# A change to a kernel

A Trainium2 kernel in raw Bass. Each change is traced through the code before it is run; then its result is given, and at the end why.

## The inputs

The reference program's inputs, by name, type and shape:

~~~text
x: float32 [2, 64, 64, 256]
L0_conv_Wq: float32 [256, 256]
L0_conv_Wk: float32 [256, 256]
L0_conv_Wv1: float32 [256, 256]
L0_conv_Wv2: float32 [256, 256]
L0_conv_Wo: float32 [256, 256]
L0_conv_ln_agg_g: float32 [256]
L0_conv_ln_agg_b: float32 [256]
L0_conv_W1: float32 [256, 512]
L0_conv_b1: float32 [512]
L0_conv_W2: float32 [512, 256]
L0_conv_b2: float32 [256]
L0_conv_ln_out_g: float32 [256]
L0_conv_ln_out_b: float32 [256]
L1_conv_mh_in_w: float32 [1160, 256]
L1_conv_mh_conv_w: float32 [640, 1, 4]
L1_conv_mh_conv_b: float32 [640]
L1_conv_mh_dt_bias: float32 [8]
L1_conv_mh_A_log: float32 [8]
L1_conv_mh_D: float32 [8]
L1_conv_mh_norm_w: float32 [512]
L1_conv_mh_out_w: float32 [256, 512]
L1_conv_mv_in_w: float32 [1160, 256]
L1_conv_mv_conv_w: float32 [640, 1, 4]
L1_conv_mv_conv_b: float32 [640]
L1_conv_mv_dt_bias: float32 [8]
L1_conv_mv_A_log: float32 [8]
L1_conv_mv_D: float32 [8]
L1_conv_mv_norm_w: float32 [512]
L1_conv_mv_out_w: float32 [256, 512]
L1_conv_fc_w: float32 [256, 1024]
L1_conv_fc_b: float32 [256]
~~~

## The kernel

This version passes the check below. Parts that the changes do not touch are left out, as marked.

~~~python
from contextlib import ExitStack
import concourse.bass as bass
from concourse import mybir
F32 = mybir.dt.float32
F32R = mybir.dt.float32r
ALU = mybir.AluOpType
ACT = mybir.ActivationFunctionType
AX_X = mybir.AxisListType.X
P = 128
BANK = 512
B, N, E = 2, 64, 256
H = 8
DK = E // H
PAIRS = H // 2
TOK = B * N * N
KT = E // P
# ... lines 17 to 19 left out
STRIP_D = DK // (2 * STRIPS)
# ... lines 21 to 23 left out
DI = 2 * E
DS = 64
NH = 8
HD = DI // NH
CT = DI // P
TAPS = 4
XB0 = DI
DT0 = DI + DI + 2 * DS
DPROJ = DT0 + NH
L = 64
CHUNK = 512
TT = CHUNK // P
SEQS = CHUNK // L
NCHUNK = TOK // CHUNK
A_LOG_MAX = 80.0
def need(eng, sem, value):
    if isinstance(value, int) and value <= 0:
        return
    eng.wait_ge(sem, value)
def need_apart(eng, passed, *waits):
    for sem, value in waits:
        need(eng, sem, value)
    eng.sem_inc(passed, 1)
class FirstV:
# ... lines 48 to 54 left out
    def load(sp, tile, src, pr, b, done):
        for h2 in range(2):
            sp.dma_start(tile[h2 * N:(h2 + 1) * N, :, :],
                         src[bass.ds(pr, 1), b, h2].rearrange("o l i d -> (o l) i d")).then_inc(done, 16)
# ... lines 59 to 61 left out
    def sb(self, name, shape, dt=F32):
        return self.ctx.enter_context(self.nc.sbuf_tensor(f"{self.tag}_{name}", shape, dt))
    def banks(self, n=8):
        return [self.ctx.enter_context(self.nc.psum_tensor(f"{self.tag}_bank{i}", [P, BANK], F32)) for i in range(n)]
    def sem(self, name):
        return self.nc.alloc_semaphore(name=f"{self.tag}_{name}")
class Chain:
    def __init__(self, eng, sem, base=0):
        self.eng, self.sem, self.base, self.n = eng, sem, base, 0
    def mark(self, ins):
        self.n += 1
        ins.then_inc(self.sem, 1)
# ... lines 74 to 77 left out
    def link(self, ins):
        self.mark(ins)
# ... lines 80 to 85 left out
def block_projections(nc, x, W, qk_dram, v_dram):
    STEPS = TOK // CHUNK
    with ExitStack() as ctx:
        t_ = Tools(nc, ctx, "prj")
        sb, sem = t_.sb, t_.sem
# ... lines 91 to 93 left out
        wqk = sb("wqk", [P, 2, KT, E])
        wv = sb("wv", [P, KT, 2, E])
        wqk_ = {n: sb(f"wqk_{n}", [P, 2, KT, E], F32R) for n in ("hi", "lo")}
        wv_ = {n: sb(f"wv_{n}", [P, KT, 2 * E], F32R) for n in ("hi", "lo")}
        xin = [sb(f"xin{u}", [P, TT, E]) for u in range(2)]
        xT = {n: [sb(f"xT{u}_{n}", [P, KT, CHUNK], F32R) for u in range(2)] for n in ("hi", "lo")}
# ... lines 100 to 149 left out
        TERMS = [(k, xn, wn) for k in range(KT) for xn, wn in SPLIT]
        @block.tensor
        def _(pe):
            def turn(t, u):
                pe.wait_ge(x_loaded[u], (t // 2) * 16 + 16)
                need(pe, xT_lo_ready, 2 * t)
                for k in range(KT):
# ... lines 157 to 183 left out
        def evacuate(eng, copy, mine):
            by_qk, by_v = ((qk_by_act, v_by_act), (qk_by_dve, v_by_dve))[mine]
            def copy_xT(t, u):
                need(eng, v_done, TT * (t - 1))
                for k in range(KT):
# ... lines 189 to 206 left out
            if mine == 1:
                for n, (src, loaded, parts) in enumerate(((wqk[:, :, :, :], qk_w_loaded, wqk_),
# ... lines 209 to 212 left out
                    copy(hi, src).then_inc(w_split, 1)
                    eng.wait_ge(w_split, 2 * n + 1)
                    eng.tensor_tensor(lo, src, hi, ALU.subtract).then_inc(w_split, 1)
# ... lines 216 to 221 left out
        def _(act):
            evacuate(act, lambda o, i: act.activation(o, i, ACT.Copy), 0)
# ... lines 224 to 226 left out
def block_softmax(nc, qk_dram, att, first):
# ... lines 228 to 232 left out
    with ExitStack() as ctx:
        t_ = Tools(nc, ctx, "smx")
        sb, sem = t_.sb, t_.sem
# ... lines 236 to 256 left out
        def _(sp):
            def load(pr):
# ... lines 259 to 262 left out
                for c in range(N // KL):
                    need(sp, scored, pr * NB + (c - 1) * (KL // LB))
                    for b in range(B):
                        for h2 in range(2):
                            lo = (2 * b + h2) * DK
                            src = qk_dram[E + pr * 64 + h2 * DK:E + pr * 64 + (h2 + 1) * DK,
                                          b * N * N + c * KL * N:b * N * N + (c + 1) * KL * N]
                            sp.dma_start(kb[c % 2][lo:lo + DK, :, h2, :], src.rearrange("p (l j) -> p l j", l=KL))\
# ... lines 271 to 278 left out
        def _(pool):
# ... lines 280 to 282 left out
            for pr in range(PAIRS):
                pool.wait_ge(inverted, pr * 2 + 1)
                for half in range(2):
                    v = raws[pr % 2][:, 0, half * HL:(half + 1) * HL, :]
                    pool.tensor_tensor(v, v, rinv[:, 0, :].unsqueeze(1).broadcast_to((P, HL, N)), ALU.mult)\
# ... lines 288 to 320 left out
        def _(act):
            def copy_scores(pr, first, last):
                for g in range(first, last):
# ... lines 324 to 326 left out
                    act.activation(raws[pr % 2][:, :, g * LB:(g + 1) * LB, :],
                                   S_[g % NS][:, :].rearrange("p (l h j) -> p h l j", l=LB, h=2), ACT.Copy)\
                        .then_inc(s_copied, 1)
            def exps(pr, h):
                for half in range(2):
                    act.wait_ge(shifted, pr * 4 + 2 * h + half + 1)
                    v = raws[pr % 2][:, h, half * HL:(half + 1) * HL, :]
                    act.activation(v, v, ACT.Exp, scale=SCALE).then_inc(exped, 1)
            def copy_att(pr):
                for g in range(N // JB):
                    act.wait_ge(turned, pr * (N // JB) + g + 1)
                    act.activation(att[:, pr, :, g * JB:(g + 1) * JB].rearrange("p m j -> p j m"),
                                   T_[g % 4][:, :].rearrange("p (j m) -> p j m", j=JB), ACT.Copy).then_inc(t_copied, 1)
# ... lines 340 to 349 left out
        def _(dve):
            for pr in range(PAIRS):
# ... lines 352 to 361 left out
                for h in range(2):
# ... lines 363 to 365 left out
                    dve.tensor_reduce(rsum[:, h, :], raw[:, h, :, :].rearrange("p l j -> p j l"), AX_X, ALU.add)\
# ... lines 367 to 370 left out
                for half in range(2):
                    v = raw[:, 1, half * HL:(half + 1) * HL, :]
                    dve.tensor_tensor(v, v, rinv[:, 1, :].unsqueeze(1).broadcast_to((P, HL, N)), ALU.mult)\
                        .then_inc(normed[1], 1)
def block_trilinear(nc, first, att, out_dram):
    G = 16
# ... lines 377 to 382 left out
    with ExitStack() as ctx:
        t_ = Tools(nc, ctx, "tri")
        sb, sem = t_.sb, t_.sem
# ... lines 386 to 445 left out
        def multiply(eng, v2_ready, ready, v2, d0, d1):
            def combo(pr, b):
                def body(g, n):
                    eng.wait_ge(v2_ready, pr * 2 + b + 1)
                    for k in range(G):
                        need(eng, i_done, n + k - 3)
                        a = attf[:, bass.ds((n + k) * N, N)]
                        eng.tensor_tensor(av[k % 4][:, d0:d1, :], a.unsqueeze(1).broadcast_to((P, d1 - d0, N)),
                                          v2, ALU.mult).then_inc(ready, 1)
# ... lines 455 to 492 left out
        def _(act):
            act.wait_ge(sel_zeroed, 4)
            def turn_v2(pr, b):
# ... lines 496 to 499 left out
                act.activation(v2sb[:, :, :], turned[:, DD:], ACT.Copy).then_inc(v2_in_sb, 1)
                need(act, av_by_dve, c * N)
                for lo in range(0, DD, BANK // N):
                    hi = min(lo + BANK // N, DD)
                    ins = act.activation(v2d[:, lo:hi], turned[:, lo:hi], ACT.Copy)
                ins.then_inc(v2_in_ps, 1)
            def copy_sums(gi, q):
# ... lines 507 to 510 left out
                act.activation(ost[u][:, :, lo:lo + QI * N], bank[q][:, :].rearrange("p (a t) -> p a t", a=2),
                               ACT.Copy).then_inc(o_copied, 1)
            def combo(pr, b, last=False):
                c = pr * 2 + b
                def body(g, n):
                    gi = c * NG + g
                    act.wait_ge(v1_loaded, c * 32 + 32)
                    for k in range(G):
                        need(act, i_done, n + k - 3)
                        for h2 in range(2):
                            r = slice(h2 * N, (h2 + 1) * N)
                            src = v1[b][r, bass.ds(g * G + k, 1), :].rearrange("p o (g f) -> p (o g) f", f=STRIP_D)
                            lo = h2 * STRIP_D
                            act.activation(sel[k % 4][r, :, lo:lo + (STRIP_D - 1) * (M + 1) + 1:M + 1], src,
                                           ACT.Copy).then_inc(sel_ready, 1)
# ... lines 526 to 541 left out
def pipeline(eng, n, front, back):
    front(0, 0)
    for c in (0, 1):
        front(c + 1, (c + 1) % 2)
        back(c, c % 2)
    with eng.Fori(1, n // 2 - 1) as r:
        for u in range(2):
            front(r * 2 + (u + 1), (u + 1) % 2)
            back(r * 2 + u, u)
    front(n - 1, (n - 1) % 2)
    back(n - 2, n % 2)
    back(n - 1, (n - 1) % 2)
def block_mlp(nc, x, attn_dram, W, x1):
    with ExitStack() as ctx:
        t_ = Tools(nc, ctx, "mlp")
        sb, sem = t_.sb, t_.sem
# ... lines 558 to 560 left out
        wo, w1, w2 = sb("wo", [P, KT, E]), sb("w1", [P, KT, F]), sb("w2", [P, FT, E])
# ... lines 562 to 564 left out
        att = [sb(f"att{u}", [P, KT, CHUNK]) for u in range(2)]
# ... lines 566 to 568 left out
        hT = [sb(f"hT{u}", [P, KT, CHUNK]) for u in range(2)]
# ... lines 570 to 586 left out
        LINKS = (4, 4)
# ... lines 588 to 625 left out
        def _(pe):
            pe.wait_ge(ident_set, 2)
            pe.wait_ge(wo_loaded, 16)
            def times_wo(c, u):
                pe.wait_ge(in_loaded[u], (c // 2) * 32 + 32)
                need(pe, hT_ready, 2 * c)
                for t in range(TT):
                    for k in range(KT):
                        mm = pe.matmul(WO_[t // 2][:, (t % 2) * E:(t % 2 + 1) * E], att[u][:, k, t * P:(t + 1) * P],
                                       wo[:, k, :], start=(k == 0), stop=(k == KT - 1))
                    if t % 2:
                        mm.then_inc(wo_done, 1)
            def turn_h(c, u):
                pe.wait_ge(h_ready, c + 1)
                for k in range(KT):
# ... lines 641 to 643 left out
            def mlp(c, u, turn_next):
                pe.wait_ge(hT_ready, 2 * c + 2)
                for m in range(FT):
                    need(pe, hid_ready, FT * (c - 1) + m + 1)
                    for k in range(KT):
                        mm = pe.matmul(HID_[m][:, :], w1[:, k, m * P:(m + 1) * P], hT[u][:, k, :],
                                       start=(k == 0), stop=(k == KT - 1))
# ... lines 651 to 676 left out
        def _(act):
# ... lines 678 to 682 left out
            def copy_hT(c, u):
                for k in range(KT):
                    act.wait_ge(h_turned, 2 * c + k + 1)
                    act.activation(hT[u][:, k, :], WO_[k][:, :], ACT.Copy).then_inc(hT_ready, 1)
# ... lines 687 to 708 left out
        def _(dve):
# ... lines 710 to 712 left out
            def layer_norm(n, c, chain, v, out, gain, bias, done):
                for t in range(TT):
                    ins = dve.bn_stats(stats[n][:, t, :], v[:, t, :])
                chain.mark(ins)
                need_apart(dve, passed, (f_chain if n == 0 else b_chain, chain.value()))
                for t in range(TT):
                    ins = dve.bn_aggr(mv[n][:, t, :], stats[n][:, t, :])
                ins.then_inc(moments[n], 1)
# ... lines 721 to 723 left out
                for t in range(TT):
                    ins = dve.tensor_scalar(out[:, t, :], v[:, t, :], mv[n][:, t, 0:1], rstd[n][:, t:t + 1],
                                            ALU.subtract, ALU.mult)
                chain.link(ins)
                chain.link(dve.tensor_tensor(out[:, :, :], out[:, :, :], wide(gain), ALU.mult))
                dve.tensor_tensor(out[:, :, :], out[:, :, :], wide(bias), ALU.add).then_inc(done, 1)
            def front(c, u):
                chain = Chain(dve, f_chain, c * LINKS[0])
                dve.wait_ge(in_loaded[u], (c // 2) * 32 + 32)
                need(dve, h_turned, 2 * c - 2)
                for half in range(2):
                    dve.wait_ge(wo_done, 2 * c + half + 1)
                    s = slice(2 * half, 2 * half + 2)
                    dve.tensor_tensor(h[u][:, s, :], WO_[half][:, :].rearrange("p (t e) -> p t e", t=2),
                                      xin[u][:, s, :], ALU.add).then_inc(added, 1)
                dve.wait_ge(added, 2 * c + 2)
                layer_norm(0, c, chain, h[u], h[u], row["g1"], row["be1"], h_ready)
                dve.wait_ge(h_ready, c + 1)
            def back(c, u):
                chain = Chain(dve, b_chain, c * LINKS[1])
                dve.tensor_tensor(hb[u][:, :, :], h[u][:, :, :], wide(row["b2"]), ALU.add).then_inc(b2_added, 1)
                dve.wait_ge(b2_added, c + 1)
                for half in range(2):
                    dve.wait_ge(w2_done, 2 * c + half + 1)
                    s = slice(2 * half, 2 * half + 2)
                    dve.tensor_tensor(hb[u][:, s, :], OUT_[half][:, :].rearrange("p (t e) -> p t e", t=2),
                                      hb[u][:, s, :], ALU.add).then_inc(w2_added, 1)
                dve.wait_ge(w2_added, 2 * c + 2)
                need(dve, o_stored[u], (c // 2) * 16)
                layer_norm(1, c, chain, hb[u], o[u], row["g2"], row["be2"], o_ready)
            pipeline(dve, NCHUNK, front, back)
def block_mamba(nc, W, x1, out, prev, cols):
    with ExitStack() as ctx:
        t_ = Tools(nc, ctx, "mv" if cols else "mh")
        sb, sem = t_.sb, t_.sem
        bank = t_.banks()
        XT_ = bank[0:2]
        PR_ = bank[2:5]
        G_ = bank[5]
        Y0_ = bank[6:8]
        PAIR = SEQS // 2
        ident, ones_blk, ones_blk_r = sb("ident", [P, P]), sb("ones_blk", [P, P]), sb("ones_blk_r", [P, P], F32R)
        diag, diag0 = sb("diag", [P, L]), sb("diag0", [P, L])
        ones = sb("ones", [P, 32])
        pick = sb("pick", [P, 1])
        eps = sb("eps", [P, 1])
        win_hi, win_lo = sb("win_hi", [P, KT, DPROJ], F32R), sb("win_lo", [P, KT, DPROJ], F32R)
        wf = sb("wf", [P, CT, E])
        out_w, fcw = sb("out_w", [P, KT, DI]), sb("fcw", [P, 2 * KT, E])
        cw, cb = sb("cw", [P, CT + 1, TAPS]), sb("cb", [P, CT + 1])
        dskip, normw = sb("dskip", [P, CT]), sb("normw", [P, CT])
        dtb, nega, bias = sb("dtb", [P, NH]), sb("nega", [P, NH]), sb("bias", [P, E])
        xin = [sb(f"xin{u}", [P, TT, E]) for u in range(2)]
# ... lines 777 to 783 stand in the diff
        zs = [sb(f"zs{u}", [P, CT, CHUNK]) for u in range(2)]
        small = {n: sb(n, [P, TT, NH]) for n in ("x_dt", "absx", "e", "u", "iz", "den", "rden", "num", "num2", "lp",
                                                 "dt", "prod", "dA")}
        dtT = sb("dtT", [NH, CHUNK])
        dtT_copied, dt_turned = sem("dtT_copied"), sem("dt_turned")
        dA_split, win_split, x_split = sem("dA_split"), sem("win_split"), sem("x_split")
        lnu = sb("lnu", [P, TT, NH])
        xtok = sb("xtok", [P, PAIR, DI])
        dA_hi, dA_lo = sb("dA_hi", [P, TT, NH], F32R), sb("dA_lo", [P, TT, NH], F32R)
        spread = [sb(f"spread{n}", [P, PAIR, NH, L], F32R) for n in ("hi", "lo")]
        inj = sb("inj", [P, PAIR, NH, L])
# ... lines 795 to 806 stand in the diff
        absx_ready, e_ready, u_ready, ln_ready = sem("absx_ready"), sem("e_ready"), sem("u_ready"), sem("ln_ready")
        dt_chain, prod_ready, dA_ready = sem("dt_chain"), sem("prod_ready"), sem("dA_ready")
        xtok_done, xtok_copied, g_done = sem("xtok_done"), sem("xtok_copied"), sem("g_done")
        spread_ready, inj_ready = sem("spread_ready"), sem("inj_ready")
        da_done, scanned, s_ready = sem("da_done"), sem("scanned"), sem("s_ready")
        y_done, y_read, gated, squared, z_silued = (sem("y_done"), sem("y_read"), sem("gated"), sem("squared"),
                                                    sem("z_silued"))
        ss_done, ss_copied, col_done, col_read, rstd_ready = (sem("ss_done"), sem("ss_copied"), sem("col_done"),
                                                              sem("col_read"), sem("rstd_ready"))
        out_done, out_read, passed = sem("out_done"), sem("out_read"), sem("passed")
        o_stored = [sem(f"o_stored{u}") for u in range(2)]
        pv_loaded = [sem(f"pv_loaded{u}") for u in range(2)] if cols else None
        NCONST = 13 + CT
        NACT = 2 * CT + 1
        PER_IO = 16 if not cols else 4 * 16
        rows = {n: a.rearrange("(c t p) e -> c p t e", t=TT, p=P) for n, a in (("x", x1), ("o", out))}
        grid = {n: a.rearrange("(b h c t q) e -> b q h c t e", b=B, h=N, t=2, q=2)
                for n, a in (("x", x1), ("o", out), ("p", prev if cols else x1))}
        block = ctx.enter_context(nc.Block())
        def stages(eng, step):
            step(-1, 1, False)
            step(0, 0, False)
            step(1, 1, False)
            with eng.Fori(1, NCHUNK // 2 - 1) as r:
                for u in range(2):
                    step(r * 2 + u, u, False)
            step(NCHUNK - 2, 0, False)
            step(NCHUNK - 1, 1, True)
        def is_chunk(c):
            return not (isinstance(c, int) and c >= NCHUNK)
        def started(c):
            return not (isinstance(c, int) and c < 0)
        @block.sync
        def _(sp):
            def move(name, c, tile, to_dram, done):
                if not cols:
                    a, b = tile[:, :, :], rows[name][c]
                    sp.dma_start(*((b, a) if to_dram else (a, b))).then_inc(done, 16)
                    return
                for b in range(B):
                    for q in range(2):
                        a = tile[q * L:(q + 1) * L, 2 * b:2 * b + 2, :]
                        d = grid[name][b, q, :, c]
                        sp.dma_start(*((d, a) if to_dram else (a, d))).then_inc(done, 16)
            def load(c, u):
                need(sp, turned, 2 * c - 2)
                move("x", c, xin[u], False, in_loaded[u])
            def load_prev(c, u):
                if cols:
                    need(sp, out_read, TT * (c - 1))
                    move("p", c, pv[u], False, pv_loaded[u])
            def step(c, u, last):
                if not started(c):
                    return
                if is_chunk(c + 2):
                    load(c + 2, u)
                sp.wait_ge(out_read, TT * c + TT)
                move("o", c, ot[u], True, o_stored[u])
                if is_chunk(c + 2):
                    load_prev(c + 2, u)
            load(0, 0)
            sp.dma_start(win, W["in_wT"].rearrange("(k p) n -> p k n", p=P)).then_inc(win_loaded, 16)
            sp.dma_start(dtb[:, :], W["dt_bias"].partition_broadcast(P)).then_inc(w_loaded, 16)
            sp.dma_start(nega[:, :], W["A_log"].partition_broadcast(P)).then_inc(w_loaded, 16)
            sp.dma_start(cw[:], W["conv_w"]).then_inc(w_loaded, 16)
            sp.dma_start(cb[:], W["conv_b"]).then_inc(w_loaded, 16)
            out_side = [(out_w[:, :, :], W["out_w"].rearrange("(k p) n -> p k n", p=P)),
                        (fcw[:, :, :], W["fc_wT"].rearrange("(k p) n -> p k n", p=P)),
                        (dskip[:, :], W["D"]), (normw[:, :], W["norm_w"])]
            if not cols:
                out_side.append((bias[:, :], W["fc_b"].partition_broadcast(P)))
            for dst, src in out_side:
                sp.dma_start(dst, src).then_inc(out_w_loaded, 16)
            load(1, 1)
            load_prev(0, 0)
            load_prev(1, 1)
            stages(sp, step)
            for u in range(2):
                sp.wait_ge(o_stored[u], NCHUNK // 2 * PER_IO)
        @block.gpsimd
        def _(pool):
            make_identity(pool, ident, const_set)
            pool.memset(ones[:, :], 1.0).then_inc(const_set, 1)
            pool.memset(pick[:, :], 0.0).then_inc(const_set, 1)
            pool.memset(eps[:, :], EPS).then_inc(const_set, 1)
            pool.memset(ones_blk[:, :], 0.0).then_inc(const_set, 1)
            pool.wait_ge(const_set, 6)
            for m in range(CT):
                pool.memset(pick[m * 32:m * 32 + 1, :], 1.0).then_inc(const_set, 1)
            pool.wait_ge(const_set, 6 + CT)
            for q in range(2):
                r = slice(q * L, (q + 1) * L)
                pool.memset(ones_blk[r, r], 1.0).then_inc(const_set, 1)
                pool.tensor_copy(diag[r, :], ident[r, r]).then_inc(const_set, 1)
                pool.tensor_copy(diag0[r, :], ident[r, r]).then_inc(const_set, 1)
            pool.wait_ge(const_set, 12 + CT)
# ... lines 903 to 910 stand in the diff
            def A(c):
                need_apart(pool, passed, (dA_ready, c + 1), (spread_ready, 2 * PAIR * c))
                pool.tensor_copy(dA_hi[:, :, :], small["dA"][:, :, :]).then_inc(dA_split, 1)
                pool.wait_ge(dA_split, 2 * c + 1)
                pool.tensor_tensor(dA_lo[:, :, :], small["dA"][:, :, :], dA_hi[:, :, :], ALU.subtract)\
                    .then_inc(dA_split, 1)
                pool.wait_ge(dA_split, 2 * c + 2)
                for p in range(PAIR):
                    need(pool, da_done, PAIR * (c - 1) + p + 1)
                    for part, dA in zip(spread, (dA_hi, dA_lo)):
                        pool.tensor_tensor(part[:, p], diag0[:, :].unsqueeze(1).broadcast_to((P, NH, L)),
                                           dA[:, p, :].unsqueeze(2).broadcast_to((P, NH, L)), ALU.mult)\
                            .then_inc(spread_ready, 1)
                    need(pool, scanned, PAIR * (c - 1) + p + 1)
                    pool.tensor_tensor(inj[:, p], diag[:, :].unsqueeze(1).broadcast_to((P, NH, L)),
                                       small["dt"][:, p, :].unsqueeze(2).broadcast_to((P, NH, L)), ALU.mult)\
                        .then_inc(inj_ready, 1)
            stages(pool, step)
        @block.tensor
        def _(pe):
            pe.wait_ge(const_set, NCONST + 1)
            def fold():
                pe.wait_ge(fc_summed, 1)
                for m in range(CT):
                    for k in range(KT):
                        mm = pe.matmul(Y0_[m // 2][:, (m % 2) * E:(m % 2 + 1) * E], out_w[:, k, m * P:(m + 1) * P],
                                       fcw[:, k, :], start=(k == 0), stop=(k == KT - 1))
                mm.then_inc(folded, 1)
                pe.wait_ge(wf_ready, CT)
            def products_of_b_c(c, u):
                need_apart(pe, passed, (silued, 6 * c + 6), (col_read, c))
                for s in range(SEQS):
                    mm = pe.matmul(G_[(s % 2) * L:(s % 2 + 1) * L, (s // 2) * L:(s // 2 + 1) * L],
                                   bc[u][:, 0, s * L:(s + 1) * L], bc[u][:, 1, s * L:(s + 1) * L],
                                   start=True, stop=True)
                mm.then_inc(g_done, 1)
            def spread_decay(c, p):
                if p == 0:
                    pe.wait_ge(proj_by_act, NACT * (c + 1))
                elif p == 3:
                    pe.wait_ge(scanned, PAIR * c + 1)
                pe.wait_ge(spread_ready, 2 * (PAIR * c + p + 1))
                for n in range(2):
                    mm = pe.matmul(PR_[(p + 1) % 3][:, :], ones_blk_r[:, :], spread[n][:, p].rearrange("p h t -> p (h t)"),
                                   start=(n == 0), stop=(n == 1))
                mm.then_inc(da_done, 1)
            def turn_x(c, u):
                pe.wait_ge(silued, 6 * c + CT)
                for p in range(PAIR):
                    if p < 2 and is_chunk(c + 1):
                        pe.wait_ge(x_split, 2 * (c + 1) + p + 1)
                    elif p < 2:
                        pe.wait_ge(y_read, 4 * (c - 1) + p + 3)
                    else:
                        pe.wait_ge(xtok_copied, PAIR * c + p - 1)
                    for m in range(CT):
                        mm = pe.transpose(XT_[p % 2][:, m * P:(m + 1) * P], xc[u][:, m, p * P:(p + 1) * P],
                                          ident[:, :])
                    mm.then_inc(xtok_done, 1)
            def sum_squares(c):
                pe.wait_ge(squared, 2 * c + 2)
                for m in range(CT):
                    mm = pe.matmul(G_[m * 32:(m + 1) * 32, :], ones[:, :], sq[:, m, :], start=True, stop=True)
                mm.then_inc(ss_done, 1)
            def project(c, t):
                for m in range(CT):
                    mm = pe.matmul(Y0_[t // 2][:, (t % 2) * E:(t % 2 + 1) * E], y[:, m, t * P:(t + 1) * P],
                                   wf[:, m, :], start=(m == 0), stop=(m == CT - 1))
                if t % 2:
                    mm.then_inc(out_done, 1)
            def columns(c):
                pe.wait_ge(ss_copied, c + 1)
                for t in range(TT):
                    mm = pe.matmul(G_[:, t:t + 1], ssr[:, t * P:(t + 1) * P], pick[:, :], start=True, stop=True)
                mm.then_inc(col_done, 1)
            def turn_x1(c, u):
                pe.wait_ge(in_loaded[u], (c // 2) * PER_IO + PER_IO)
                for k in range(KT):
                    need(pe, y_read, 4 * (c - 2) + 3 + k)
                    for t in range(TT):
                        mm = pe.transpose(XT_[k][:, t * P:(t + 1) * P], xin[u][:, t, k * P:(k + 1) * P], ident[:, :])
                    mm.then_inc(turned, 1)
            def in_proj(c, j):
                if j == 0:
                    pe.wait_ge(x_split, 2 * c + 2)
                if j < 2:
# ... lines 997 to 1003 stand in the diff
                if j == 0:
                    for i, (k, x, w) in enumerate(terms):
                        mm = pe.matmul(PR_[0][0:NH, :], w[:, k, DT0:DPROJ], x[:, k, :],
                                       start=(i == 0), stop=(i == len(terms) - 1))
                else:
                    col = XB0 + (j - 1) * P if j <= CT + 1 else (j - CT - 2) * P
                    for i, (k, x, w) in enumerate(terms):
                        mm = pe.matmul(PR_[j % 3][:, :], w[:, k, col:col + P], x[:, k, :],
                                       start=(i == 0), stop=(i == len(terms) - 1))
                mm.then_inc(proj_done, 1)
            def turn_dt(c):
                need_apart(pe, passed, (dtT_copied, c + 1))
                for t in range(TT):
                    mm = pe.transpose(PR_[0][:, t * NH:(t + 1) * NH], dtT[:, t * P:(t + 1) * P], ident[0:NH, 0:NH])
                mm.then_inc(dt_turned, 1)
            def y_products(c, half, q):
                if half == 0 and q == 0:
                    pe.wait_ge(xtok_copied, PAIR * c + PAIR)
                    pe.wait_ge(s_ready, PAIR * c + PAIR)
                if half == 0:
                    need_apart(pe, passed, (out_read, TT * (c - 1) + 2 * q + 2))
                r = slice(q * L, (q + 1) * L)
                for hp in range(2):
                    for p in range(PAIR):
                        for h2 in range(2):
                            h = 4 * half + 2 * hp + h2
                            col = (hp * PAIR + p) * L
                            mm = pe.matmul((Y0_, XT_)[half][q][h2 * HD:(h2 + 1) * HD, col:col + L],
                                           xtok[r, p, h * HD:(h + 1) * HD], S[r, p, h, :],
                                           start=True, stop=True)
                mm.then_inc(y_done, 1)
            def step(c, u, last):
                for j in range(2 * CT + 2):
                    if not last:
                        in_proj(c + 1, j)
                    if not last and j == 1:
                        turn_dt(c + 1)
                    if started(c) and 2 <= j < 6:
                        y_products(c, (j - 2) // 2, j % 2)
                if started(c):
                    sum_squares(c)
                if is_chunk(c + 2):
                    turn_x1(c + 2, u)
                if started(c):
                    project(c, 0)
                    columns(c)
                    for t in range(1, TT):
                        project(c, t)
                if not last:
                    turn_x(c + 1, 1 - u)
                    products_of_b_c(c + 1, 1 - u)
                    for p in range(PAIR):
                        spread_decay(c + 1, p)
                if not started(c):
                    fold()
            turn_x1(0, 0)
            pe.wait_ge(win_split, 4)
            stages(pe, step)
        @block.scalar
        def _(act):
            def copy_x1(c):
                for k in range(KT):
                    act.wait_ge(turned, 2 * c + k + 1)
# ... lines 1067 to 1082 stand in the diff
                copy_x(c, 1)
                act.wait_ge(prod_ready, c + 1)
                need(act, dA_split, 2 * c)
                act.activation(small["dA"][:, :, :], small["prod"][:, :, :], ACT.Exp).then_inc(dA_ready, 1)
                for m in range(2, CT + 1):
                    copy_x(c, m)
            def copy_z(c, u, m):
                need(act, gated, 2 * (c - 1))
                j = CT + 2 + m
                act.wait_ge(proj_done, (2 * CT + 2) * c + j + 1)
                act.activation(zs[u][:, m, :], PR_[j % 3][:, :], ACT.Copy).then_inc(proj_by_act, 1)
            def square(c, half):
                if half == 0:
                    need(act, ss_done, c)
                act.wait_ge(gated, 2 * c + half + 1)
                s = slice(2 * half, 2 * half + 2)
                act.activation(sq[:, s, :], y[:, s, :], ACT.Square).then_inc(squared, 1)
            def copy_sums(c):
                act.wait_ge(ss_done, c + 1)
                act.activation(ssr[:, :], G_[:, :], ACT.Copy).then_inc(ss_copied, 1)
            def mean_square(c):
                act.wait_ge(col_done, c + 1)
                need(act, rstd_ready, c)
                act.activation(rms[:, :], G_[:, 0:TT], ACT.Sqrt, scale=1.0 / DI, bias=eps[:, :]).then_inc(col_read, 1)
            def silus(c, u):
                need(act, y_read, 4 * (c - 1))
                need(act, g_done, c - 1)
                for m in range(CT):
                    act.wait_ge(conv_done, (CT + 1) * c + m + 1)
                    act.activation(xc[u][:, m, :], cv[:, m, :], ACT.Silu, bias=cb[:, m:m + 1]).then_inc(silued, 1)
                act.wait_ge(conv_done, (CT + 1) * c + CT + 1)
                for n in range(2):
                    r = slice(n * DS, (n + 1) * DS)
                    act.activation(bc[u][:, n, :], cv[r, CT, :], ACT.Silu, bias=cb[r, CT:CT + 1]).then_inc(silued, 1)
            def silu_z(c, u):
                act.wait_ge(proj_by_act, NACT * (c + 1))
                act.activation(zs[u][:, :, :], zs[u][:, :, :], ACT.Silu).then_inc(z_silued, 1)
            def copy_xtok(c):
                need(act, y_done, 4 * c)
                for p in range(PAIR):
                    act.wait_ge(xtok_done, PAIR * c + p + 1)
                    act.activation(xtok[:, p, :], XT_[p % 2][:, :], ACT.Copy).then_inc(xtok_copied, 1)
            def step(c, u, last):
                if not last:
                    softplus_and_copies(c + 1)
                if started(c):
                    square(c, 0)
                if not last:
                    copy_z(c + 1, 1 - u, 0)
                    copy_z(c + 1, 1 - u, 1)
# ... lines 1133 to 1139 left out
                if is_chunk(c + 2):
# ... lines 1141 to 1145 left out
                    copy_xtok(c + 1)
                    silu_z(c + 1, 1 - u)
            copy_x1(0)
            act.wait_ge(w_loaded, 16 * 4)
            act.wait_ge(const_set, NCONST + 1)
            act.wait_ge(nega_chain, 1)
            act.activation(nega[:, :], nega[:, :], ACT.Exp).then_inc(nega_chain, 1)
            stages(act, step)
        @block.vector
        def _(dve):
            dve.wait_ge(win_loaded, 16)
            for k in range(KT):
                dve.tensor_copy(win_hi[:, k], win[:, k]).then_inc(win_split, 1)
            dve.wait_ge(win_split, 2)
            for k in range(KT):
                dve.tensor_tensor(win_lo[:, k], win[:, k], win_hi[:, k], ALU.subtract).then_inc(win_split, 1)
            def set_nega():
                dve.wait_ge(w_loaded, 16 * 4)
                dve.tensor_scalar(nega[:, :], nega[:, :], A_LOG_MAX, None, ALU.min).then_inc(nega_chain, 1)
                dve.wait_ge(nega_chain, 2)
                dve.tensor_scalar(nega[:, :], nega[:, :], -1.0, None, ALU.mult).then_inc(nega_chain, 1)
                dve.wait_ge(nega_chain, 3)
            def sum_fc():
                dve.wait_ge(out_w_loaded, 16 * (4 if cols else 5))
                dve.tensor_tensor(fcw[:, 0:KT, :], fcw[:, 0:KT, :], fcw[:, KT:, :], ALU.add).then_inc(fc_summed, 1)
            def scale_by_norm():
                dve.wait_ge(folded, 1)
                for m in range(CT):
                    dve.tensor_scalar(wf[:, m, :], Y0_[m // 2][:, (m % 2) * E:(m % 2 + 1) * E], normw[:, m:m + 1],
                                      None, ALU.mult).then_inc(wf_ready, 1)
            def A(c):
                def scan(p):
                    dve.wait_ge(da_done, PAIR * c + p + 1)
                    dve.wait_ge(inj_ready, PAIR * c + p + 1)
                    dve.tensor_tensor_scan(decay[p][:, :], PR_[(p + 1) % 3][:, :],
                                           inj[:, p].rearrange("p h t -> p (h t)"), 0.0, ALU.mult, ALU.add)\
                        .then_inc(scanned, 1)
                def times_g(p):
                    dve.wait_ge(scanned, PAIR * c + p + 1)
                    dve.tensor_tensor(S[:, p], decay[p][:, :].rearrange("p (h t) -> p h t", h=NH),
                                      G_[:, p * L:(p + 1) * L].unsqueeze(1).broadcast_to((P, NH, L)), ALU.mult)\
                        .then_inc(s_ready, 1)
                need(dve, s_ready, PAIR * c)
                for p in range(PAIR):
                    scan(p)
                dve.wait_ge(g_done, c + 1)
                need(dve, y_done, 4 * c)
                for p in range(PAIR):
                    times_g(p)
            def split_x1(c):
# ... lines 1196 to 1218 stand in the diff
                chain = Chain(dve, dt_chain, DT_LINKS * c)
                dve.wait_ge(dt_turned, c + 1)
                need(dve, dt_chain, DT_LINKS * c)
                dve.tensor_tensor(s["x_dt"], PR_[0][:, 0:TT * NH].rearrange("p (t h) -> p t h", t=TT),
                                  dtb[:, :].unsqueeze(1).broadcast_to((P, TT, NH)), ALU.add).then_inc(dt_read, 1)
                dve.wait_ge(dt_read, c + 1)
                dve.scalar_tensor_tensor(out=s["absx"], in0=s["x_dt"], scalar=-1.0, in1=s["x_dt"],
                                         op0=ALU.mult, op1=ALU.max).then_inc(absx_ready, 1)
                dve.wait_ge(e_ready, c + 1)
                need(dve, inj_ready, PAIR * c)
                dve.tensor_scalar(s["u"], s["e"], 1.0, None, ALU.add).then_inc(u_ready, 1)
                dve.wait_ge(u_ready, c + 1)
                chain.link(dve.tensor_scalar(s["iz"], s["u"], 1.0, None, ALU.is_equal))
# ... lines 1232 to 1238 stand in the diff
                chain.link(dve.tensor_tensor(s["num"], lnu[:, :, :], s["iz"], ALU.add))
                chain.link(dve.tensor_tensor(s["num2"], s["num"], s["e"], ALU.mult))
                chain.link(dve.tensor_tensor(s["lp"], s["num2"], s["rden"], ALU.mult))
                chain.link(dve.scalar_tensor_tensor(out=s["dt"], in0=s["x_dt"], scalar=0.0, in1=s["lp"],
# ... lines 1243 to 1257 stand in the diff
                    need(dve, out_done, 2 * c)
                    need(dve, squared, 2 * c)
                    dve.wait_ge(z_silued, c + 1)
                for q in range(2):
                    dve.wait_ge(y_done, 4 * c + 2 * half + q + 1)
                    for hp in range(2):
                        m = 2 * half + hp
                        pq = "p (a q t) -> p q a t"
                        ins = dve.scalar_tensor_tensor(
                            out=y[:, m, :].rearrange(pq, q=2, t=L)[:, q],
                            in0=xc[u][:, m, :].rearrange(pq, q=2, t=L)[:, q], scalar=dskip[:, m:m + 1],
                            in1=(Y0_, XT_)[half][q][:, hp * PAIR * L:(hp + 1) * PAIR * L]
                            .rearrange("p (a t) -> p a t", t=L), op0=ALU.mult, op1=ALU.add)
                    ins.then_inc(y_read, 1)
                dve.wait_ge(y_read, 4 * c + 2 * half + 2)
                s = slice(2 * half, 2 * half + 2)
                dve.tensor_tensor(y[:, s, :], y[:, s, :], zs[u][:, s, :], ALU.mult).then_inc(gated, 1)
            def E_(c, u):
                if cols:
                    dve.wait_ge(pv_loaded[u], (c // 2) * PER_IO + PER_IO)
                dve.wait_ge(col_read, c + 1)
                need(dve, out_read, TT * c)
                dve.reciprocal(rstd[:, :], rms[:, :]).then_inc(rstd_ready, 1)
                dve.wait_ge(rstd_ready, c + 1)
                need(dve, o_stored[u], (c // 2) * PER_IO)
                for t in range(TT):
                    dve.wait_ge(out_done, 2 * c + t // 2 + 1)
                    dve.scalar_tensor_tensor(out=ot[u][:, t, :], in0=Y0_[t // 2][:, (t % 2) * E:(t % 2 + 1) * E],
                                             scalar=rstd[:, t:t + 1], in1=pv[u][:, t, :] if cols else bias[:, :],
                                             op0=ALU.mult, op1=ALU.add).then_inc(out_read, 1)
            def step(c, u, last):
                def y_of_last(half):
                    if started(c):
                        C(c, u, half)
                if last:
                    y_of_last(0)
                    y_of_last(1)
                else:
                    convolve_and_dt(c + 1, y_of_last)
                if started(c):
                    E_(c, u)
                if not started(c):
                    sum_fc()
                if not last:
                    A(c + 1)
                if not started(c):
                    scale_by_norm()
            split_x1(0)
            set_nega()
            stages(dve, step)
# ... lines 1308 to 1327 left out
def kernel(**inputs):
# ... lines 1329 to 1343 left out
    for d, blocks in (("mv", slice(0, 2 * E)), ("mh", slice(2 * E, 4 * E))):
        g = {n: a[f"L1_conv_{d}_{n}"] for n in ("in_w", "conv_w", "conv_b", "dt_bias", "A_log", "D", "norm_w", "out_w")}
        arrays[d + "_in_wT"] = np.ascontiguousarray(g["in_w"].T)
        arrays[d + "_conv_w"] = np.ascontiguousarray(g["conv_w"].reshape(CT + 1, P, TAPS).transpose(1, 0, 2))
# ... lines 1348 to 1359 left out
~~~

## The check

Each version is built for the chip and then run in the instruction-level simulator with its race detector on. The run must end, and the outputs must be finite and agree with the reference within bounds. A version can fail by a data race, a semaphore race, a deadlock, NaN or inf, wrong values, a read of memory that it has not written, or a refusal by the build. The simulator fills memory that was never written with NaN and refuses most reads of bytes that still belong to an earlier tile. The race detector takes semaphore waits and drains, with what follows from them, as order. Queue order serves between TensorE's matmuls and transposes, except in the row-tile case below; on another engine it does not order a compute instruction's write after an earlier compute instruction's read, whatever the distance. It also counts as data races, when nothing orders them, two engines on one PSUM bank and 32-partition quadrant, reads included; two matmuls from different row tiles of one tiling mode into one bank and quadrant; and two Pool instructions in which different Q7 cores both read or both write the same 16 partitions, the cores being counted from each operand's start partition. A wait on an engine's compute instruction covers its earlier compute instructions. Most reads of SBUF or PSUM bytes last written under another tensor's name are refused, padding included.

## Change 1, to the kernel above

~~~diff
--- before.py
+++ after.py
@@ -777,7 +777,6 @@
         pv = [sb(f"pv{u}", [P, TT, E]) for u in range(2)] if cols else None
         ot = [sb(f"ot{u}", [P, TT, E]) for u in range(2)]
         xT_hi, xT_lo = sb("xT_hi", [P, KT, CHUNK], F32R), sb("xT_lo", [P, KT, CHUNK], F32R)
-        xp = sb("xp", [P, CT + 1, SEQS, L + TAPS - 1])
         cv = sb("cv", [P, CT + 1, CHUNK])
         xc = [sb(f"xc{u}", [P, CT, CHUNK]) for u in range(2)]
         bc = [sb(f"bc{u}", [DS, 2, CHUNK]) for u in range(2)]
@@ -795,12 +794,12 @@
         decay = [sb(f"decay{p}", [P, NH * L]) for p in range(PAIR)]
         S = sb("S", [P, PAIR, NH, L])
         y, sq = sb("y", [P, CT, CHUNK]), sb("sq", [P, CT, CHUNK])
-        win = xp[:, :, :, :].rearrange("p m s t -> p (m s t)")[:, 0:KT * DPROJ].rearrange("p (k n) -> p k n", k=KT)
+        win = cv[:, :, :].rearrange("p m t -> p (m t)")[:, 0:KT * DPROJ].rearrange("p (k n) -> p k n", k=KT)
         ssr = sb("ssr", [P, CHUNK])
         rms, rstd = sb("rms", [P, TT]), sb("rstd", [P, TT])
         const_set, w_loaded, folded, wf_ready = sem("const_set"), sem("w_loaded"), sem("folded"), sem("wf_ready")
         win_loaded, out_w_loaded = sem("win_loaded"), sem("out_w_loaded")
-        fc_summed, nega_chain, xp_zeroed = sem("fc_summed"), sem("nega_chain"), sem("xp_zeroed")
+        fc_summed, nega_chain = sem("fc_summed"), sem("nega_chain")
         in_loaded = [sem(f"in_loaded{u}") for u in range(2)]
         turned, xT_copied, proj_done, proj_by_act = sem("turned"), sem("xT_copied"), sem("proj_done"), sem("proj_by_act")
         dt_read, conv_chain, conv_done, silued = sem("dt_read"), sem("conv_chain"), sem("conv_done"), sem("silued")
@@ -903,8 +902,6 @@
             pool.memset(diag0[:, 0:1], 0.0).then_inc(const_set, 1)
             pool.wait_ge(const_set, NCONST)
             pool.tensor_copy(ones_blk_r[:, :], ones_blk[:, :]).then_inc(const_set, 1)
-            pool.wait_ge(win_split, 4)
-            pool.memset(xp[:, :, :, :], 0.0).then_inc(xp_zeroed, 1)
             def step(c, u, last):
                 if not last:
                     A(c + 1)
@@ -997,7 +994,9 @@
                     need(pe, scanned, PAIR * (c - 1) + 3 + j)
                 elif j == 3:
                     pe.wait_ge(dt_read, c + 1)
-                elif j > 3:
+                elif 3 < j <= CT + 4:
+                    pe.wait_ge(conv_done, (CT + 1) * c + j - 3)
+                elif j > CT + 4:
                     pe.wait_ge(proj_by_act, NACT * c + j - 3)
                 xT_, win_ = {"hi": xT_hi, "lo": xT_lo}, {"hi": win_hi, "lo": win_lo}
                 terms = [(k, xT_[xn], win_[wn]) for k in range(KT) for xn, wn in SPLIT]
@@ -1067,16 +1066,15 @@
                     act.activation(xT_hi[:, k, :], XT_[k][:, :], ACT.Copy).then_inc(xT_copied, 1)
             def copy_x(c, m):
                 act.wait_ge(proj_done, (2 * CT + 2) * c + m + 2)
-                act.activation(xp[:, m, :, TAPS - 1:], PR_[(m + 1) % 3][:, :].rearrange("p (s t) -> p s t", s=SEQS),
-                               ACT.Copy).then_inc(proj_by_act, 1)
+                act.activation(cv[:, m, :], PR_[(m + 1) % 3][:, :], ACT.Copy, scale=cw[:, m, TAPS - 1:TAPS])\
+                    .then_inc(proj_by_act, 1)
             def softplus_and_copies(c):
                 act.wait_ge(proj_done, (2 * CT + 2) * c + 1)
                 act.activation(dtT[:, :], PR_[0][0:NH, :], ACT.Copy).then_inc(dtT_copied, 1)
                 act.wait_ge(absx_ready, c + 1)
                 act.activation(small["e"][:, :, :], small["absx"][:, :, :], ACT.Exp, scale=-1.0).then_inc(e_ready, 1)
                 if isinstance(c, int) and c == 0:
-                    act.wait_ge(xp_zeroed, 1)
-                need(act, conv_done, (CT + 1) * c)
+                    act.wait_ge(win_split, 4)
                 copy_x(c, 0)
                 act.wait_ge(u_ready, c + 1)
                 act.activation(lnu[:, :, :], small["u"][:, :, :], ACT.Ln).then_inc(ln_ready, 1)
@@ -1196,23 +1194,20 @@
                 for k in range(KT):
                     dve.wait_ge(xT_copied, 2 * c + k + 1)
                     dve.tensor_tensor(xT_lo[:, k, :], XT_[k][:, :], xT_hi[:, k, :], ALU.subtract).then_inc(x_split, 1)
-            CONV = ([(0, 0), (0, 1), (1, 0), (0, 2), (1, 1), (0, 3), (1, 2), (0, 4), (1, 3), (1, 4)]
-                    + [(k, m) for k in range(2, TAPS) for m in range(CT + 1)])
-            LINKED = (TAPS - 1) * (CT + 1)
+            CONV = [(0, 1), (0, 2), (1, 1), (0, 3), (1, 2), (2, 1), (1, 3), (2, 2), (3, 1), (2, 3), (3, 2), (4, 1),
+                    (3, 3), (4, 2), (4, 3)]
+            LINKS = [x for x in CONV if x[1] < TAPS - 1]
             def conv(c, i):
-                k, m = CONV[i]
-                if k == 0:
+                m, back = CONV[i]
+                if back == 1:
                     dve.wait_ge(proj_by_act, NACT * c + m + 1)
                 else:
-                    dve.wait_ge(conv_chain, LINKED * c + CONV.index((k - 1, m)) + 1)
-                src = xp[:, m, :, k:k + L]
-                dst = cv[:, m, :].rearrange("p (s t) -> p s t", s=SEQS)
-                if k == 0:
-                    ins = dve.tensor_scalar(dst, src, cw[:, m, 0:1], None, ALU.mult)
-                else:
-                    ins = dve.scalar_tensor_tensor(out=dst, in0=src, scalar=cw[:, m, k:k + 1], in1=dst,
-                                                   op0=ALU.mult, op1=ALU.add)
-                ins.then_inc(conv_done if k == TAPS - 1 else conv_chain, 1)
+                    dve.wait_ge(conv_chain, len(LINKS) * c + LINKS.index((m, back - 1)) + 1)
+                dst = cv[:, m, :].rearrange("p (s t) -> p s t", s=SEQS)[:, :, back:]
+                src = PR_[(m + 1) % 3][:, :].rearrange("p (s t) -> p s t", s=SEQS)[:, :, 0:L - back]
+                dve.scalar_tensor_tensor(out=dst, in0=src, scalar=cw[:, m, TAPS - 1 - back:TAPS - back], in1=dst,
+                                         op0=ALU.mult, op1=ALU.add)\
+                    .then_inc(conv_done if back == TAPS - 1 else conv_chain, 1)
             DT_LINKS = 7
             def convolve_and_dt(c, y_of_last):
                 s = {n: v[:, :, :] for n, v in small.items()}
@@ -1232,7 +1227,6 @@
                 chain.link(dve.scalar_tensor_tensor(out=s["den"], in0=s["u"], scalar=-1.0, in1=s["iz"],
                                                     op0=ALU.add, op1=ALU.add))
                 chain.mark(dve.reciprocal(s["rden"], s["den"]))
-                need(dve, silued, 6 * c)
                 conv(c, 0)
                 chain.wait()
                 dve.wait_ge(ln_ready, c + 1)
@@ -1243,15 +1237,15 @@
                                                     op0=ALU.max, op1=ALU.add))
                 dve.tensor_tensor(s["prod"], s["dt"], nega[:, :].unsqueeze(1).broadcast_to((P, TT, NH)), ALU.mult)\
                     .then_inc(prod_ready, 1)
-                for i in range(1, 5):
+                for i in range(1, 4):
                     conv(c, i)
                 y_of_last(0)
-                conv(c, 5)
-                conv(c, 6)
+                for i in range(4, 8):
+                    conv(c, i)
                 y_of_last(1)
-                for i in range(7, len(CONV)):
+                for i in range(8, len(CONV)):
                     conv(c, i)
-                    if i == 12 and is_chunk(c + 1):
+                    if i == 11 and is_chunk(c + 1):
                         split_x1(c + 1)
             def C(c, u, half):
                 if half == 0:
~~~

### Trace

1. The diff, hunk by hunk.
- Hunk 1: the padded buffer `xp` is removed.
- Hunk 2: `win` becomes a view of `cv`; `xp_zeroed` is removed.
- Hunk 3: Pool's `wait_ge(win_split, 4)` and the memset of `xp` go.
- Hunk 4: `in_proj` for j = 4..8 waits on `conv_done`; j = 9 keeps `proj_by_act`.
- Hunk 5: `copy_x` writes `cv[:, m]` from `PR_[(m+1)%3]`, scaled by tap 3; `act.wait_ge(win_split, 4)` at c = 0; `need(act, conv_done, (CT + 1) * c)` is removed.
- Hunk 6: `conv` reads the PSUM bank directly and adds in place into `cv`; new `CONV`, `LINKS`.
- Hunk 7: `need(dve, silued, 6 * c)` is removed.
- Hunk 8: the conv calls are regrouped; `split_x1` moves to i == 11.

2. Constants: CT = 4, DPROJ = 512+512+128+8 = 1160, NACT = 9, SEQS = 8, NCHUNK = 16. `win` needs 2·1160 = 2320 columns, and `cv` has 5·512 = 2560, so it fits. SBUF use only shrinks.

3. `win` inside `cv`. The DMA writes it under `cv`'s name, VectorE reads it after `win_loaded` and brings `win_split` to 4. ScalarE's first overwrite, `copy_x(0, 0)`, stands behind `act.wait_ge(win_split, 4)`. Each `copy_x` writes all 512 columns of `cv[:, m]`, so no column is read unwritten. The removed Pool wait guarded only the memset.

4. Operands. `copy_x` is a Copy with a `[128,1]` scale pointer from PSUM to SBUF in fp32; `cw` is covered by `act.wait_ge(w_loaded, 16 * 4)`, which counts all four DMAs. `conv` has one PSUM tensor input, one SBUF input and an SBUF scalar, all from partition 0. The Trainium skill's page "PSUM — Partial Sum Buffer" allows VectorE at most one tensor input from PSUM; that holds. Arithmetic: cv[t] = w3·x[t] + Σ w(3−back)·x[t−back] for t ≥ back within a sequence, equal to the zero-padded form.

5. Chain counts. `LINKS` holds the ten entries with back < 3: (0,1),(0,2),(1,1),(1,2),(2,1),(2,2),(3,1),(3,2),(4,1),(4,2). (0,2) waits 10c+1, (0,3) 10c+2, (4,3) 10c+10; at c = 15 that is 160. `conv_done` rises at (0,3),(1,3),..,(4,3), in order of m, five per chunk, matching `silus`' wait `5c + m + 1`. `proj_by_act` takes 5 copy_x plus 4 copy_z = 9, so `9c + m + 1` names `copy_x(c, m)`.

6. Banks. Projection j goes to `PR_[j % 3]`; x tile m is j = m+1. j = 4 overwrites the bank of m = 0 and waits `conv_done ≥ 5c+1`; j = 8 overwrites the bank of m = 4 and waits 5c+5; j = 9 overwrites the bank of j = 6 and waits `proj_by_act ≥ 9c+6`, which is `copy_z(c, 0)`. Each conv follows its `copy_x`, so ScalarE's read of the bank is covered too. VectorE and ScalarE on one bank: `conv(m)` waits for `copy_x(m)`; `copy_x(m+3)` waits for `proj_done`, which follows `conv_done` of m. `PR_[0]`: the dt read precedes j = 3 by `dt_read`. No bank conflict in these lines.

7. Does the new waiting close a cycle? PE order for step c: in(0), in(1), turn_dt, in(2), y00, in(3), y01, in(4), y10, in(5), y11, in(6..9). VectorE: conv 0..3 (`conv_done` 1), C(0) needs y00, y01, both before in(4). Conv 4..7: (2,1) needs `copy_x(2)`, which needs in(3) and `prod_ready`, issued earlier; (1,3) gives `conv_done` 2, so in(5) and y11 run and C(1) passes. (3,1) needs in(4), (4,1) needs in(5). ScalarE: `square(c,0)` needs C(0) only; `copy_z(0)` needs in(6), which needs `conv_done` 3 from i = 9. `split_x1(c+2)` at i = 11 waits on `xT_copied ≥ 2(c+2)+1`... with the argument chunk: in step c, `convolve_and_dt(c+1)` calls `split_x1(c+2)`, which needs `copy_x1(c+2)`, which needs `turn_x1(c+2)`, issued by PE after in(7), in(8), in(9). In(7) waits for `conv_done ≥ 5(c+1)+4`.

8. Which index gives the fourth increment? `CONV` by index: 0 (0,1), 1 (0,2), 2 (1,1), 3 (0,3), 4 (1,2), 5 (2,1), 6 (1,3), 7 (2,2), 8 (3,1), 9 (2,3), 10 (3,2), 11 (4,1), 12 (3,3), 13 (4,2), 14 (4,3). The fourth is i = 12 and the fifth i = 14, both after `split_x1`, which is called right after i = 11.

9. The first trip, step c = −1. VectorE runs `convolve_and_dt(0)`. Conv 0..11 give `conv_done` = 3 (i = 3, 6, 9). Then `i == 11 and is_chunk(1)` calls `split_x1(1)`: `dve.wait_ge(xT_copied, 2*1 + 0 + 1)` = 3. `copy_x1(0)` before the stages gave 2. The third increment comes from `copy_x1(1)`, which waits `turned ≥ 3`. `turn_x1(0, 0)` gave 2; the third comes from `turn_x1(c + 2, u)` = `turn_x1(1, 1)`, which PE's `step` issues after the whole `for j in range(2 * CT + 2)` loop.

10. In that loop PE runs `in_proj(0, j)`. j = 4, 5, 6 wait for `conv_done` 1, 2, 3 and pass. j = 7 satisfies `3 < j <= CT + 4` and waits for `conv_done ≥ 5·0 + 7 − 3 = 4`. Only VectorE increments `conv_done`, at i = 12, behind its wait on `xT_copied ≥ 3`. PE waits on VectorE, VectorE on ScalarE's copy, and that copy on PE's `turned`. The place of `copy_x1` in ScalarE's `step` is among the lines left out; the cycle does not depend on it, since `act.wait_ge(turned, 2 * c + k + 1)` is printed and `turn_x1` is the only printed increment of `turned` in this block. In the version before the change j = 7 waited on `proj_by_act` only, which no instruction behind `split_x1` fed. The run stops on every schedule in step −1 of the first `block_mamba`.

11. The removed waits. `need(dve, silued, 6 * c)` kept the writes to `cv` behind `silus(c−1)`'s reads. The first writer is now ScalarE itself, with no printed direct wait. `copy_x(c, 0)` waits for `proj_done ≥ 10c+2`, given by PE after `products_of_b_c(c−1)` waited `silued ≥ 6(c−1)+6` through `need_apart`; that chain appears to order it. In any case this first matters at c = 1, which the run does not reach. `need(act, conv_done, 5c)` is likewise void at c = 0.

12. Is there a fault before the stop? Up to i = 11 of chunk 0, `cv[:, m]` is written by ScalarE, then updated by VectorE behind `proj_by_act` and `conv_chain`; banks are ordered as in step 6; `win` as in step 3. `silus(0)` would read only behind `conv_done`. No race shows in that stretch.

13. Weighing. The cycle of steps 9 and 10 is certain on every schedule and is met on the first trip of the first Mamba block. The write-after-read on `cv` of step 11 lies later and seems ordered through TensorE. A refusal of the Copy with a pointer scale is a small remaining risk at build time; the Trainium skill's page "ScalarE: Activation LUTs" describes per-partition scale pointers as a normal operand. The version is expected to deadlock, with PE at `conv_done ≥ 4` and VectorE at `xT_copied ≥ 3`.

Verdict before the run: it deadlocks (chance of passing: 2 in 100).

### Result

The version deadlocked.

~~~text
DeadlockException: Deadlock detected!
simulate(): machine quiescent with 58 timeline(s) still parked — deadlock:
  core 0 I-11197: parked on SemWait { wait: SyncWait { sync_type: semaphore, id: 149, ant_name: Some("mh_out_read"), wait_mode: sem_ge_imm, wait_value: Some(4), wait_reg: None }, receive_overhead_ns: 0 }
  core 0 I-11310: parked on SemWait { wait: SyncWait { sync_type: semaphore, id: 129, ant_name: Some("mh_dA_ready"), wait_mode: sem_ge_imm, wait_value: Some(2), wait_reg: None }, receive_overhead_ns: 8 }
  core 0 I-11561: parked on SemWait { wait: SyncWait { sync_type: semaphore, id: 121, ant_name: Some("mh_conv_done"), wait_mode: sem_ge_imm, wait_value: Some(4), wait_reg: None }, receive_overhead_ns: 29 }
~~~

## Trying a fix

Steps 9 and 10 found it: `mh_conv_done` at 4, I-11561's line, is `in_proj(0, 7)`; three of 58 parked timelines are printed. Since j = 8 needs count 5, given only at i = 14, `split_x1` must follow that, not merely i = 12.

~~~diff
--- before.py
+++ after.py
@@ -1246,5 +1246,5 @@
                 for i in range(8, len(CONV)):
                     conv(c, i)
-                    if i == 11 and is_chunk(c + 1):
+                    if i == 14 and is_chunk(c + 1):
                         split_x1(c + 1)
             def C(c, u, half):
~~~

All five increments of `conv_done` now precede the wait on `xT_copied`, so j = 4 to 8 pass and `turn_x1` can follow. No count or space changes. Main risk: a fault first met at chunk 1, such as `copy_x` overwriting `cv`; that write is ordered after the earlier `silus` through `silued`, TensorE and `proj_done`. ScalarE's left-out order likely stays compatible, because the earlier version also split before any `conv_done`. Chance of passing: 90 in 100.

The patched version passed the check.

The run confirms the cause and the patch: with every `conv` ahead of `split_x1`, the deadlock is gone and no later fault shows; the patched version was not run on a chip. The patch cures the fault and keeps the whole change. It gives up only the chance to run the split between the last convolutions. The forecast's remark on ScalarE's order rests on lines left out; the run bears out only that the order is compatible. Its "also" is false: the version before the change split before any `conv_done` of the chunk, and the patched version splits after all five.

## Why change 1 failed

A wait is never met when its increment is issued behind another wait that depends on it. The rule comes from the code. Before the change, `split_x1` also stood inside the loop, but `elif j > 3` made TensorE wait on `proj_by_act`, which nothing behind `split_x1` in the same step had to feed.

A chip would hang too (not run): the counts hold on every schedule, and the Trainium skill's page "Debugging Trainium Hangs" names unsatisfiable semaphore waits as a cause of hangs.

The trace in hindsight. Steps 8 to 10 decided it.

One detail in step 7 is false: "`square(c,0)` needs C(0) only". It also waits on `need(act, ss_done, c)`, which `sum_squares(c − 1)` meets one step earlier, so the finding stands.

In step 10, ScalarE does not get as far as the copy's wait on `turned`: the second `copy_z` of its `step`, printed ahead of the left-out lines, waits for `proj_done` ≥ 8, which `in_proj(0, 7)` gives. The cycle holds either way. "First `block_mamba`" rested on the unprinted call order; the message names `mh`.

Step 11's possible race on `cv` is settled for the checker: the patched version also lacks `need(dve, silued, 6 * c)` and passes. Step 13's doubt is settled as well, since the Copy with a pointer scale was built.

To carry over. When a change makes one engine wait on a counter that another engine raises late in its loop, list the waits that the second engine meets before that increment, and check whether any of them needs work that the first engine issues after its new wait. A call kept inside a reordered loop, such as `split_x1`, must be placed again against the new counts.
